# A change to a kernel

A Trainium2 kernel in raw Bass. Each change is traced through the code before it is run; then its result is given, and at the end why.

## The inputs

From the reference program:

~~~python
kernel_name = 'mk_prb_d1_jaxref_r4_6e888b'
~~~

The reference program's inputs, by name, type and shape:

~~~text
L0_attn_x: float32 [8, 1024, 256]
L0_attn_Wq: float32 [256, 256]
L0_attn_bq: float32 [256]
L0_attn_Wk: float32 [256, 256]
L0_attn_bk: float32 [256]
L0_attn_Wv: float32 [256, 256]
L0_attn_bv: float32 [256]
L0_attn_Wo: float32 [256, 256]
L0_attn_bo: float32 [256]
L0_ffn_Wg: float32 [256, 8]
L0_ffn_W1: float32 [8, 256, 352]
L0_ffn_W2: float32 [8, 256, 352]
L0_ffn_W3: float32 [8, 352, 256]
L0_ffn_Ws1: float32 [256, 704]
L0_ffn_Ws2: float32 [256, 704]
L0_ffn_Ws3: float32 [704, 256]
~~~

## The kernel

This version passes the check below. Parts that the changes do not touch are left out, as marked.

~~~python
from contextlib import ExitStack
import numpy as np
import concourse.bass as bass
from concourse import mybir
F32 = mybir.dt.float32
F32R = mybir.dt.float32r
I32 = mybir.dt.int32
ALU = mybir.AluOpType
ACT = mybir.ActivationFunctionType
AX = mybir.AxisListType
P = 128
NB, S, D = 8, 1024, 256
N = NB * S
NH, HD = 16, 16
NE, HE = 8, 352
HC = ((0, 128), (128, 128), (256, 96))
GT = 512
NG = N // GT
NT = N // P
BT = 256
NBLK = (2 * N - NE) // BT + NE
NSLOT = NBLK * BT
NCMP = N // BT
NPAIR = NB * NH // 2
NUP = 3 * NBLK
RAW = 4 * HE + 3 * D
W2_AT, W3_AT = 2 * HE, 4 * HE
PIECES = ((0, W2_AT), (W2_AT, W3_AT), (W3_AT, RAW))
SX = 2 * D
SHARED = (((0, SX), (SX, 2 * SX), (2 * SX, 3 * SX)), ((0, SX), (SX, 2 * SX), (2 * SX, 3 * SX)),
          ((0, 4 * P), (4 * P, 6 * P), (6 * P, 10 * P)))
SHARED_LOADS = (3, 3, 7)
SCALE = float(HD) ** -0.5
EPS = 1e-5
FIRST = 5
PAIR_AT = (2, 6, 11, 13)
V_AT = 10
NPAD = 8
UNITS = (1, 5), (1, 3, 5, 7), (1, 2, 3, 5, 6, 7), (1, 3)
MAX_BANKS = (2, 3, 7)
CUTS = (0, 352, 672, 2 * 512)
ORDER = "SuSuSuPSuSuSuPSuSuP"
FIRST_STEP = "SuSuSuLSuSuLSuSuLSu"
DOUBLE = (2, 6, 10, 14)
KMAX, KEXP = 52, 54
NPT = 8
SCAT_AT = 26
SEMS = (
    "c_ident c_bor c_wq c_wk c_wv c_w c_ali c_one c_pad c_r x0 x1 x2 x3 xn0 xn1 xn2 qh0 qh1 ql0 ql1 vs0 vs1 op0 op1 op2 op3 md0 md1 mx0 mx1 "
    "vst asd sdw asb ox0 ox1 zero wd xg0 xg1 sc0 sc1 wb0 wb1 wb2 xs0 xs1 xs2 xs3 yr0 yr1 xr0 xr1 oro ga0 ga1 ga2 ga3 res "
    "xt qkmm vmm mxmm smm pv obmm rtmm sct gmm up down sdn "
    "wsplh woh xh qkh vev exp acc1 rte rtc wsh sch sg hh yev och "
    "wspll bq wol ob st ag ve norm xl qkl mxred m16 mtr rcp rt rtw wslv scl hf hl ocl s1 gf fin "
    "nhalf rstd lgc pad vcp ones zmem mng mnh mnl nrm rg rtd rtm rtp rtb rts wslp xb ya"
).split()
class Turn:
    def __init__(self, e, sem):
        self.e, self.sem, self.seen = e, sem, {}
    def wait_ge(self, name, value):
        if value > self.seen.get(name, 0):
            self.seen[name] = value
            self.e.wait_ge(self.sem[name], value)
class Order:
    def run(self):
        self.begin()
        self.stats(0, 0)
        self.stats(0, 1)
        for half in range(2):
            self.norm(0, half)
        self.split_weights()
        self.columns(0)
        self.stats(1, 0)
        self.stats(1, 1)
        self.split_wo()
        self.pad(0)
        self.stats(2, 0)
        for half in range(2):
            self.norm(1, half)
        self.stats(2, 1)
        n = 0
        rows0 = 0
        for g in range(NG):
            if g + 3 < NG:
                self.stats(g + 3, 0)
            if g + 2 < NG:
                self.norm(g + 2, 0)
            if 0 < g and g + 1 < NG:
                self.columns(g + 1)
            self.pad(g + 1)
            if g == 0:
                self.ones_rows()
            for o in range(8 if g < NG - 1 else 5):
                if o < 4:
                    self.project_qk(g, o)
                else:
                    self.project_v(g, o - 4)
                if o == 4 and g == 0:
                    self.columns(1)
                if o == 7 and g == 0:
                    self.output_bias()
                if o == 1 and g + 2 < NG:
                    self.norm(g + 2, 1)
                if o == 3 and g + 3 < NG:
                    self.stats(g + 3, 1)
                if o == 3:
                    self.store_qk(g)
                if g >= FIRST and o in UNITS[max(g - NG + 4, 0)]:
                    for i in range(2):
                        self.max_unit(n, MAX_BANKS[n % 3])
                        n += 1
            if g < NG - 1:
                self.finish_v(g)
            if 0 <= g - V_AT < 2:
                self.load_v(0, g - V_AT)
                self.spread_v(0, g - V_AT)
            if rows0 == 1:
                self.place_rows(0)
            if rows0 or n >= 36:
                rows0 += 1
                if rows0 == 1:
                    self.max_rows(0)
            for r in range(4):
                if 0 <= g - PAIR_AT[r] < 2:
                    for i in range(2):
                        self.load_pair(r, 2 * (g - PAIR_AT[r]) + i)
        for s in range(8 * NPAIR):
            n = self.attention(s, n)
            if s % 8 == 0 and NPAIR - 5 <= s // 8 < NPAIR - 2:
                self.gather_weights(s // 8 - NPAIR + 5)
                self.load_slots(s // 8 - NPAIR + 5)
            if s == 8 * NPAIR - 8:
                self.load_slots(3)
            if s >= 8 * NPAIR - 8 and s % 8 in (2, 4, 6):
                self.split_block(0, s % 8 // 2 - 1)
        self.slot_columns(0)
        for s in range(8 * NPAIR, 8 * NPAIR + 2):
            n = self.attention(s, n)
        self.block_up(0, 0)
        self.split_block(1, 0)
        for b in range(NBLK):
            if b:
                self.block_up(b, 0)
            if b < NBLK - 1:
                self.slot_columns(b + 1)
            self.block_up(b, 1)
            if b == 0:
                self.heads(NPAIR - 1, 1)
            if b:
                self.block_down(b - 1)
            if b == NBLK - 1:
                self.group_columns(0)
            self.block_up(b, 2)
            if b + 3 <= NBLK + 2:
                self.gather_weights(b + 3)
            if b + 4 < NBLK:
                self.load_slots(b + 4)
            if b < 2:
                self.heads(NPAIR - 1, b + 2)
            if b == NBLK - 2:
                self.load_rows(0)
                self.load_rows(1)
                self.load_o(0)
                self.load_res(0)
        self.shared_up(0, 0)
        self.block_down(NBLK - 1)
        for x in (1, 2):
            for i in range(3):
                self.split_block(NBLK + x, i)
        for j in range(4):
            self.gather_rows(0, j)
        for g in range(NG + 1):
            if 0 < g < NG:
                self.shared_up(g, 0)
            if g >= 1:
                self.shared_down(g - 1)
            if g < NG:
                self.shared_up(g, 1)
                self.o_columns(g)
                self.shared_up(g, 2)
            if 1 <= g < NG:
                self.load_res(g)
                for j in range(4):
                    self.gather_rows(g, j)
            if g < NG:
                if g + 1 < NG:
                    self.load_o(g + 1)
                self.shared_up(g, 3)
                if g + 1 < NG:
                    self.group_columns(g + 1)
                self.shared_up(g, 4)
                self.shared_up(g, 5)
                if g + 2 < NG:
                    self.load_rows(g + 2)
        self.end()
    def attention(self, s, n):
        r, kc = divmod(s, 8)
        if s % 2 == 0:
            i = v = last = 0
            for c in FIRST_STEP if s == 0 else ORDER:
                if c == "L":
                    last += 1
                    self.project_v(NG - 1, last)
                elif c == "S":
                    if r < NPAIR:
                        self.scores(r, kc + i // 4, i // 2 % 2, i % 2)
                    i += 1
                elif c == "u":
                    if n < 32 * NPAIR:
                        self.max_unit(n)
                        n += 1
                else:
                    if v == 0 and kc == 4 and r + 1 < NPAIR:
                        self.max_rows(r + 1)
                    if s >= 2:
                        self.values(*divmod(s - 2, 8), v)
                    v += 1
            if s == 0:
                self.finish_v(NG - 1)
                self.begin_heads()
            if kc == 0:
                self.next_pair(r)
            elif kc == 6 and r + 1 < NPAIR:
                self.place_rows(r + 1)
            if kc >= 4 and r >= 1:
                self.heads(r - 1, kc // 2 - 1)
        if r % 2 == 0 and r // 2 < NE and kc == 1:
            self.pack_expert(r // 2)
        if s % 2 and s // 2 < NBLK:
            self.clear_slots(s // 2, 32 * r + 4 * kc)
        g, half = divmod(r - SCAT_AT, 2)
        if 0 <= g < NG and kc % 2:
            self.scatter_rows(g, 4 * half + kc // 2, 32 * r + 4 * kc)
        if kc == 3 and half == 0 and 0 <= g + 1 < NG:
            self.load_group(g + 1)
        if r % 8 in (3, 5) and r < NPAIR - 8:
            if kc == 1:
                self.load_v(r // 8 + 1, r % 8 // 4)
            elif kc == 7:
                self.spread_v(r // 8 + 1, r % 8 // 4)
        if s % 4 == 3:
            self.route(s // 4)
        return n
    def next_pair(self, r):
        if r >= 1:
            self.heads(r - 1, 0)
        for i in range(4):
            if 1 <= r and r + 3 < NPAIR:
                self.load_pair(r + 3, i)
        if r >= 2:
            self.heads(r - 2, 3)
    def begin(self): pass
    def stats(self, g, half): pass
    def split_weights(self): pass
    def norm(self, g, half): pass
    def columns(self, g): pass
    def split_wo(self): pass
    def pad(self, i): pass
    def ones_rows(self): pass
    def project_qk(self, g, o): pass
    def project_v(self, g, j): pass
    def output_bias(self): pass
    def store_qk(self, g): pass
    def finish_v(self, g): pass
    def max_unit(self, n, bank=None): pass
    def max_rows(self, r): pass
    def place_rows(self, r): pass
    def load_v(self, b, f): pass
    def spread_v(self, b, f): pass
    def load_pair(self, r, i): pass
    def begin_heads(self): pass
    def scores(self, r, kc, hh, half): pass
    def values(self, r, kc, v): pass
    def heads(self, r, i): pass
    def pack_expert(self, e): pass
    def clear_slots(self, b, n): pass
    def load_group(self, g): pass
    def scatter_rows(self, g, i, n): pass
    def route(self, i): pass
    def gather_weights(self, b): pass
    def load_slots(self, b): pass
    def split_block(self, b, i): pass
    def slot_columns(self, b): pass
    def block_up(self, b, hc): pass
    def block_down(self, b): pass
    def group_columns(self, g): pass
    def load_rows(self, g): pass
    def load_o(self, g): pass
    def load_res(self, g): pass
    def shared_up(self, g, j): pass
    def shared_down(self, g): pass
    def gather_rows(self, g, j): pass
    def o_columns(self, g): pass
    def end(self): pass
class Ring(Order):
    def __init__(self):
        self.turns = []
        self.run()
    def max_unit(self, n, bank=None):
        if bank is None:
            self.turns.append(("max", n))
    def route(self, i):
        if i == 15:
            self.turns += [("count", 0), ("count", 1)]
    def bank(self, what, i):
        return 4 + self.turns.index((what, i)) % 4
def rows(w):
    return w.rearrange("(c p) n -> p c n", p=P)
def unit(n):
    r, u = divmod(n, 32)
    if r < 2:
        return r, 1 - u % 2, u // 4, u // 2 % 2
    return r, 1 - u // 2 % 2, u // 4, u % 2
def up_index(g, j):
    return NUP + 6 * g + j
def pieces(b):
    return PIECES if b < NBLK else SHARED[b - NBLK]
def loads(b):
    return 16 * (b // 3 + 1) if b < NBLK else 16 * (b // 3 + SHARED_LOADS[b - NBLK])
def build(nc, t, out):
    ctx = ExitStack()
    with ctx:
        sem = {n: ctx.enter_context(nc.semaphore("s_" + n)) for n in SEMS}
        def sbuf(stack, name, shape, dt=F32):
            return stack.enter_context(nc.sbuf_tensor(name, shape, dt))
        def dram(name, shape):
            return nc.dram_tensor(name, shape, F32).ap()
        ps = ctx.enter_context(nc.psum_tensor("ps", [P, 8, 512], F32))
# ... lines 328 to 360 left out
        OPS = sbuf(ctx, "OPS", [P, 12 * S], F32R)
        QO = OPS[:, 0:4 * S].rearrange("p (k n) -> p k n", k=4)
        KO = OPS[:, 4 * S:8 * S].rearrange("p (k n) -> p k n", k=4)
        VB = sbuf(ctx, "VB", [P, 8 * S])
        vb = VB[:, :].rearrange("p (b c n) -> p b c n", b=2, c=8)
        A = ExitStack()
# ... lines 367 to 371 left out
        xt = sbuf(A, "xt", [P, 4, 4, D])
        stats = sbuf(A, "stats", [P, 2, 4, 6])
        mv = sbuf(A, "mv", [P, 2, 4, 2])
        veps = sbuf(A, "veps", [P, 2, 4])
        rstd = sbuf(A, "rstd", [P, 2, 4])
        xn = sbuf(A, "xn", [P, 3, 4, D])
        XH, XL = (sbuf(A, n, [P, 2, 2, GT], F32R) for n in ("XH", "XL"))
# ... lines 379 to 384 left out
        B = ExitStack()
# ... lines 386 to 406 left out
        C = ExitStack()
        OH, OL = (sbuf(C, n, [P, 2, GT], F32R) for n in ("OH", "OL"))
        sbuf(C, "sparec", [P, 2048])
        WR = [sbuf(C, f"WR{i}c", [P, RAW]) for i in range(3)]
        WB = [sbuf(C, "WB0c", [P, 2 * RAW], F32R)]
# ... lines 412 to 414 left out
        CH = OPS[:, 8192:10240].rearrange("p (b c n) -> p b c n", b=2, c=2)
        CL = OPS[:, 10240:12288].rearrange("p (b c n) -> p b c n", b=2, c=2)
        HH = OPS[:, 0:4096].rearrange("p (s n) -> p s n", s=8)
        HL = OPS[:, 4096:8192].rearrange("p (s n) -> p s n", s=8)
# ... lines 419 to 426 left out
        def pt(n):
            s = n % NPT
            return pta[:, s, :] if s < NPT // 2 else ptb[:, s - NPT // 2, :]
        def xslot(b):
            return xr[:, b // 2 % 2, 2 * (b % 2):2 * (b % 2) + 2, :]
        def over_tiles(a):
            return a.rearrange("p (u e) -> p u e", u=1).broadcast_to([P, NT, NE])
        def over_experts(a):
            return a.rearrange("p (n u) -> p n u", u=1).broadcast_to([P, NT, NE])
        def projections_over(w):
            w.wait_ge("lgc", NG)
            w.wait_ge("vmm", 4 * NG)
            w.wait_ge("wol", 1)
            for k in range(2):
                w.wait_ge(f"qh{k}", 16 * NG // 2)
                w.wait_ge(f"ql{k}", 16 * NG // 2)
                w.wait_ge(f"vs{k}", 16 * NG // 2)
            for k in range(3):
                w.wait_ge(f"xn{k}", 16 * len(range(k, NG, 3)))
        def attention_over(w):
            for k in range(2):
                w.wait_ge(f"ox{k}", 16 * NPAIR // 2)
            w.wait_ge("acc1", NPAIR)
            w.wait_ge("vcp", 2 * NB)
        class Tensor(Order):
            def __init__(self, e):
                self.e, self.w = e, Turn(e, sem)
            def mm(self, o, l, r, start, stop):
                return self.e.matmul(o, l, r, start=start, stop=stop)
            def mm3(self, o, ks, start=True, stop=True):
                n = 3 * len(ks)
                i = 0
                for lh, ll, rh, rl in ks:
                    for l, r in ((ll, rh), (lh, rl), (lh, rh)):
                        last = self.mm(o, l, r, start and i == 0, stop and i == n - 1)
                        i += 1
                return last
            def turn(self, o, in_):
                return self.e.transpose(o, in_, ident[:, :])
            def columns(self, g):
                w = self.w
                w.wait_ge("c_ident", 16)
                w.wait_ge("norm", 2 * g + 2)
                w.wait_ge("xh", g)
                w.wait_ge("xl", g)
                for c in range(2):
                    for j in range(4):
                        last = self.turn(ps[:, c, j * P:(j + 1) * P], xn[:, g % 3, j, c * P:(c + 1) * P])
                last.then_inc(sem["xt"], 1)
            def project_bank(self, i):
                g, o = divmod(i - 3, 8)
                if i >= 3 and o < 4:
                    self.w.wait_ge("qkh", 4 * g + o + 1)
                    self.w.wait_ge("qkl", 4 * g + o + 1)
                elif i >= 3:
                    self.w.wait_ge("vev", 4 * g + o - 3)
                return 4 + i % 3
            def project_qk(self, g, o):
                k, c0 = g % 2, (o % 2) * P
                self.w.wait_ge("xh", g + 1)
                self.w.wait_ge("xl", g + 1)
                self.w.wait_ge("wspll", 3)
                bank = self.project_bank(8 * g + o)
                self.mm3(ps[:, bank, :], [(Wqk["h"][:, o // 2, c, c0:c0 + P], Wqk["l"][:, o // 2, c, c0:c0 + P],
                                           XH[:, k, c, :], XL[:, k, c, :]) for c in range(2)]).then_inc(sem["qkmm"], 1)
            def project_v(self, g, j):
                k = g % 2
                if g < NG - 1 or j == 0:
                    bank = self.project_bank(8 * g + 4 + j)
                else:
                    bank = 3
                    self.w.wait_ge("mxred", ring.turns[0][1])
                    self.w.wait_ge("vev", 4 * g + j)
                self.mm3(ps[:, bank, 0:D + NE], [(XH[:, k, c, j * P:(j + 1) * P], XL[:, k, c, j * P:(j + 1) * P],
                                                  Wv["h"][:, c, :], Wv["l"][:, c, :])
                                                 for c in range(2)]).then_inc(sem["vmm"], 1)
            def output_bias(self):
                self.w.wait_ge("c_w", 64)
                for c in range(2):
                    q = self.mm(ps[:, 3, 0:D], bvc[:, c:c + 1].broadcast_to([P, P]), Wost[:, c, :], c == 0, c == 1)
                q.then_inc(sem["obmm"], 1)
# ... lines 508 to 522 left out
            def max_unit(self, n, bank=None):
                r, hh, i, half = unit(n)
                k, h0 = r % 4, 64 * hh
                self.w.wait_ge(f"op{k}", 256 * (r // 4 + 1))
                if bank is None:
                    bank = self.ring_bank("max", n)
                else:
                    self.w.wait_ge("mxred", n - 2)
                self.mm(ps[:, bank, :], QO[h0:h0 + KMAX, k, i * P:(i + 1) * P],
                        KO[h0:h0 + KMAX, k, half * GT:(half + 1) * GT], True, True).then_inc(sem["mxmm"], 1)
            def scores(self, r, kc, hh, half):
                k, h0, n = r % 4, 64 * hh, 32 * r + 4 * kc + 2 * hh + half
                self.w.wait_ge(f"op{k}", 256 * (r // 4 + 1))
                self.w.wait_ge(f"mx{r % 2}", 32 * (r // 2 + 1))
                if n < 3:
                    self.w.wait_ge("xh", NG)
                    self.w.wait_ge("xl", NG)
                if n == 2:
                    self.w.wait_ge("mxred", ring.turns[0][1])
                self.w.wait_ge("exp", n - 2)
                self.mm(ps[:, n % 3, :], KO[h0:h0 + KEXP, k, kc * P:(kc + 1) * P],
                        QO[h0:h0 + KEXP, k, half * GT:(half + 1) * GT], True, True).then_inc(sem["smm"], 1)
            def values(self, r, kc, v):
                b, j = divmod(r, NH // 2)
                for c in range(kc, kc + 2):
# ... lines 548 to 556 left out
                    for hh in range(2):
                        for half in range(2):
                            g4 = 2 * hh + half
                            done = self.mm(ps[32 * g4:32 * g4 + 32, 3, at],
                                           vb[:, b % 2, c, 32 * (2 * j + hh):32 * (2 * j + hh) + 32],
                                           pt(n + hh)[:, half * GT:(half + 1) * GT][:, at], c == 0 and v == 0,
                                           c == 7 and v == 2)
                    if at.stop == GT:
                        done.then_inc(sem["pv"], 1)
            def route(self, i):
                if i != 15:
                    return
                flat = rt["eq"][:, :, :].rearrange("p n e -> p (n e)")
                self.w.wait_ge("rtm", 1)
                self.w.wait_ge("c_r", 32)
                self.w.wait_ge("ones", 1)
                b0 = self.ring_bank("count", 0)
                self.mm(ps[:, b0, :], tri[:, :], flat, True, True)
                b1 = self.ring_bank("count", 1)
                self.mm(ps[:, b1, :], onesm[:, :], flat, True, True).then_inc(sem["rtmm"], 1)
            def slot_columns(self, b):
                k = b % 2
                self.w.wait_ge(f"xs{b % 4}", 16 * (b // 4 + 1))
                if b < 2:
                    self.w.wait_ge("exp", 32 * NPAIR)
                self.w.wait_ge("sch", b - 1)
                self.w.wait_ge("scl", b - 1)
                for c in range(2):
                    for j in range(2):
                        q = self.turn(ps[:, k, (2 * c + j) * P:(2 * c + j + 1) * P], xslot(b)[:, j, c * P:(c + 1) * P])
                q.then_inc(sem["sct"], 1)
            def operands(self, xh, xl, wt, at, hn):
                return [(wt[:, at + c * HE:at + c * HE + hn], wt[:, RAW + at + c * HE:RAW + at + c * HE + hn],
                         xh[:, c, :], xl[:, c, :]) for c in range(2)]
# ... lines 591 to 622 left out
            def group_columns(self, g):
                b = NBLK + g
                self.w.wait_ge(f"xr{b % 2}", 16 * (g // 2 + 1))
                self.w.wait_ge("sch", b)
                self.w.wait_ge("scl", b)
                self.w.wait_ge("och", g)
                self.w.wait_ge("ocl", g)
                for c in range(2):
                    for j in range(4):
                        q = self.turn(ps[:, c, j * P:(j + 1) * P], xr[:, b % 2, j, c * P:(c + 1) * P])
                q.then_inc(sem["sct"], 1)
# ... lines 634 to 654 left out
            def shared_operands(self, xh, xl, wt, at, step):
                return [(wt[:, at + c * step:at + c * step + P], wt[:, RAW + at + c * step:RAW + at + c * step + P],
                         xh[:, c, :], xl[:, c, :]) for c in range(2)]
# ... lines 658 to 684 left out
        class Scalar(Order):
            def __init__(self, e):
                self.e, self.w = e, Turn(e, sem)
            def begin(self):
                e = self.e
                e.dma_start(Wst[:, 0, :, :], rows(t["Wq"])).then_inc(sem["c_wq"], 16)
                e.dma_start(Wst[:, 1, :, :], rows(t["Wk"])).then_inc(sem["c_wk"], 16)
                e.dma_start(Wvst[:, :, 0:D], rows(t["Wv"])).then_inc(sem["c_wv"], 16)
                e.dma_start(Wvst[:, :, D:D + NE], rows(t["Wg"])).then_inc(sem["c_wv"], 16)
            def split_weights(self):
                e = self.e
                self.w.wait_ge("c_wq", 16)
                e.activation(Wqk["h"][:, 0, :, :], Wst[:, 0, :, :], ACT.Copy, scale=SCALE).then_inc(sem["wsplh"], 1)
                self.w.wait_ge("c_wk", 16)
                e.copy(Wqk["h"][:, 1, :, :], Wst[:, 1, :, :]).then_inc(sem["wsplh"], 1)
                self.w.wait_ge("c_wv", 32)
                e.copy(Wv["h"][:, :, :], Wvst[:, :, :]).then_inc(sem["wsplh"], 1)
            def split_wo(self):
                self.w.wait_ge("c_w", 64)
                self.e.copy(WoH[:, :, :], Wost).then_inc(sem["woh"], 1)
            def columns(self, g):
                self.w.wait_ge("vmm", 4 * (g - 1))
                self.w.wait_ge("xt", g + 1)
                self.e.copy(XH[:, g % 2, :, :], ps[:, 0:2, :]).then_inc(sem["xh"], 1)
            def project_qk(self, g, o):
                k, bank = g % 2, 4 + (8 * g + o) % 3
                self.w.wait_ge("bq", 1)
                self.w.wait_ge("wol", 1)
                self.w.wait_ge(f"qh{k}", 16 * (g // 2))
                self.w.wait_ge(f"ql{k}", 16 * (g // 2))
                self.w.wait_ge("qkmm", 4 * g + o + 1)
                self.e.activation(qkH[:, k, o, :], ps[:, bank, :], ACT.Identity,
                                  bias=bqk[:, o:o + 1]).then_inc(sem["qkh"], 1)
            def project_v(self, g, j):
                k, bank = g % 2, 4 + (8 * g + 4 + j) % 3 if g < NG - 1 or j == 0 else 3
                self.w.wait_ge(f"vs{k}", 16 * (g // 2))
                self.w.wait_ge("lgc", g - 1)
                if g == 1:
                    self.w.wait_ge("obmm", 1)
                self.w.wait_ge("vmm", 4 * g + j + 1)
                self.e.copy(vs[:, k, j, :], ps[:, bank, 0:D + NE]).then_inc(sem["vev"], 1)
            def scores(self, r, kc, hh, half):
                m, n = 16 * r + 2 * kc + hh, 32 * r + 4 * kc + 2 * hh + half
                if m % NPT >= NPT // 2:
                    for k in range(2):
                        self.w.wait_ge(f"qh{k}", 16 * NG // 2)
                        self.w.wait_ge(f"ql{k}", 16 * NG // 2)
                self.w.wait_ge("pv", m // 2 - 3)
                self.w.wait_ge("smm", n + 1)
                self.e.activation(pt(m)[:, half * GT:(half + 1) * GT], ps[:, n % 3, :], ACT.Exp).then_inc(sem["exp"], 1)
            def values(self, r, kc, v):
                if kc == 6 and v == 2:
                    projections_over(self.w)
                    self.w.wait_ge(f"ox{r % 2}", 16 * (r // 2))
                    self.w.wait_ge("pv", 8 * (r + 1))
                    self.e.copy(accs[:, r % 2, :], ps[:, 3, :]).then_inc(sem["acc1"], 1)
            def route(self, i):
                if i == 11:
                    self.w.wait_ge("rtd", 1)
                    self.e.activation(rs["s"][:, :], rs["s"][:, :], ACT.Exp).then_inc(sem["rte"], 1)
                elif i == 15:
                    self.w.wait_ge("rtmm", 1)
                    for j, counts in enumerate((rt["rk"], rt["pa"])):
                        self.e.copy(counts[:, :, :].rearrange("p n e -> p (n e)"), ps[:, ring.bank("count", j), :]
                                    ).then_inc(sem["rtc"], 1)
            def split_block(self, b, i):
                if b > NBLK + 2:
                    return
                lo, hi = pieces(b)[i]
                self.w.wait_ge(f"wb{b % 3}", loads(b))
                self.w.wait_ge("down", b - 2)
                if b in (1, 2):
                    self.w.wait_ge("acc1", NPAIR)
                    self.w.wait_ge("zero", 16 * NBLK)
                    self.w.wait_ge("wd", 80 * NE)
                self.e.copy(WB[b % 3][:, lo:hi], WR[b % 3][:, lo:hi]).then_inc(sem["wsh"], 1)
            def slot_columns(self, b):
                k = b % 2
                self.w.wait_ge("up", 3 * (b - 1))
                self.w.wait_ge("sct", b + 1)
                self.e.copy(CH[:, k, :, 0:BT], ps[:, k, :].rearrange("p (c n) -> p c n", c=2)).then_inc(sem["sch"], 1)
            def block_up(self, b, hc):
                hn, n = HC[hc][1], 3 * b + hc
                s, k, bank = n % 8, n % 4, 2 + n % 4
                self.w.wait_ge("hf", n - 3)
                self.w.wait_ge("up", n + 1)
                self.e.activation(sgq[0:hn, k, :], ps[0:hn, bank, 0:BT], ACT.Silu).then_inc(sem["sg"], 1)
                if b or hc:
                    self.split_block(b + 1, hc)
                self.w.wait_ge("down", (n - 8) // 3 + 1)
                self.w.wait_ge("hf", n + 1)
                self.e.copy(HH[0:hn, s, 0:BT], hfq[0:hn, k, :]).then_inc(sem["hh"], 1)
            def block_down(self, b):
                k, bank = b % 2, 6 + b % 2
                self.w.wait_ge(f"yr{k}", 16 * (b // 2))
                self.w.wait_ge("down", b + 1)
                self.e.copy(yr[:, k, 0:2, :].rearrange("p j d -> p (j d)"), ps[:, bank, :]).then_inc(sem["yev"], 1)
            def group_columns(self, g):
                b = NBLK + g
                self.w.wait_ge("up", NUP + 6 * (g - 1) if g > 1 else 3 * (b - 1))
                self.w.wait_ge("sct", b + 1)
                self.e.copy(CH[:, b % 2, :, :], ps[:, 0:2, :]).then_inc(sem["sch"], 1)
            def o_columns(self, g):
                self.w.wait_ge("sdn", 4 * g)
                self.w.wait_ge("oro", 32 * (g + 1))
                self.e.copy(OH[:, :, :], orow[:, :, :]).then_inc(sem["och"], 1)
# ... lines 791 to 809 left out
        class Vector(Order):
            def __init__(self, e):
                self.e, self.w = e, Turn(e, sem)
            def stats(self, g, half):
                e, k = self.e, g % 2
                self.w.wait_ge(f"x{g % 4}", 16 * (g // 4 + 1))
                for j in (2 * half, 2 * half + 1):
                    q = e.bn_stats(stats[:, k, j, :], xt[:, g % 4, j, :])
                q.then_inc(sem["st"], 1)
                if half:
                    self.w.wait_ge("st", 2 * g + 2)
                    for j in range(4):
                        q = e.bn_aggr(mv[:, k, j, :], stats[:, k, j, :])
                    q.then_inc(sem["ag"], 1)
                    self.w.wait_ge("ag", g + 1)
                    e.tensor_scalar(veps[:, k, :], mv[:, k, :, 1], EPS, None, ALU.add).then_inc(sem["ve"], 1)
            def split_weights(self):
                e = self.e
                self.w.wait_ge("wsplh", 1)
                e.scalar_tensor_tensor(Wqk["l"][:, 0, :, :], Wst[:, 0, :, :], SCALE, Wqk["h"][:, 0, :, :].bitcast(F32),
                                       ALU.mult, ALU.subtract).then_inc(sem["wspll"], 1)
                self.w.wait_ge("wsplh", 2)
                e.tensor_tensor(Wqk["l"][:, 1, :, :], Wst[:, 1, :, :], Wqk["h"][:, 1, :, :].bitcast(F32),
                                ALU.subtract).then_inc(sem["wspll"], 1)
                self.w.wait_ge("wsplh", 3)
                e.tensor_tensor(Wv["l"][:, :, :], Wvst[:, :, :], Wv["h"][:, :, :].bitcast(F32),
                                ALU.subtract).then_inc(sem["wspll"], 1)
            def split_wo(self):
                e = self.e
                self.w.wait_ge("c_w", 64)
                e.tensor_scalar(bqk[:, 0:2], bqk[:, 0:2], SCALE, None, ALU.mult).then_inc(sem["bq"], 1)
                self.w.wait_ge("woh", 1)
                e.tensor_tensor(WoL[:, :, :], Wost, WoH[:, :, :].bitcast(F32), ALU.subtract).then_inc(sem["wol"], 1)
            def output_bias(self):
                self.w.wait_ge("c_bor", 16)
                self.w.wait_ge("obmm", 1)
                self.e.tensor_tensor(bor[:, :], ps[:, 3, 0:D], bor[:, :], ALU.add).then_inc(sem["ob"], 1)
            def norm(self, g, half):
                k, n = g % 2, g % 3
                self.w.wait_ge("rstd", g + 1)
                self.w.wait_ge("xt", g - 2)
                self.w.wait_ge(f"xn{n}", 16 * (g // 3))
                for j in (2 * half, 2 * half + 1):
                    q = self.e.tensor_scalar(xn[:, n, j, :], xt[:, g % 4, j, :], mv[:, k, j, 0:1],
                                             rstd[:, k, j:j + 1], ALU.subtract, ALU.mult)
                q.then_inc(sem["norm"], 1)
            def columns(self, g):
                k = g % 2
                self.w.wait_ge("vmm", 4 * (g - 1))
                self.w.wait_ge("xh", g + 1)
                self.e.tensor_tensor(XL[:, k, :, :], ps[:, 0:2, :], XH[:, k, :, :].bitcast(F32),
                                     ALU.subtract).then_inc(sem["xl"], 1)
            def project_qk(self, g, o):
                k, bank = g % 2, 4 + (8 * g + o) % 3
                self.w.wait_ge("bq", 1)
                self.w.wait_ge(f"ql{k}", 16 * (g // 2))
                self.w.wait_ge("qkh", 4 * g + o + 1)
                self.e.scalar_tensor_tensor(qkL[:, k, o, :], ps[:, bank, :], bqk[:, o:o + 1],
                                            qkH[:, k, o, :].bitcast(F32), ALU.add, ALU.subtract
                                            ).then_inc(sem["qkl"], 1)
            def max_unit(self, n, bank=None):
                u = n % 32
                r, hh, i, half = unit(n)
                bank = ring.bank("max", n) if bank is None else bank
                if u // 2 not in DOUBLE or r < 2:
                    self.w.wait_ge("mxmm", n + 1)
                    self.e.reduce_max(mx[:, r % 2, hh, i, half:half + 1], ps[:, bank, :], AX.X).then_inc(sem["mxred"], 1)
                elif half:
                    self.w.wait_ge("mxmm", n + 1)
                    self.e.reduce_max(mx[:, r % 2, hh, i, :], ps[:, bank - 1:bank + 1, :], AX.X).then_inc(sem["mxred"], 2)
                if u == 0 and r:
                    self.fold(r - 1)
                elif n == 32 * NPAIR - 1:
                    self.fold(r)
            def fold(self, r):
                self.w.wait_ge("mxred", 32 * (r + 1))
                self.w.wait_ge("mnl", r - 1)
                self.e.tensor_reduce(m16[:, r % 2, :, :], mx[:, r % 2, :, :, :], AX.X, ALU.max).then_inc(sem["m16"], 1)
            def max_rows(self, r):
                self.w.wait_ge("mnl", r + 1)
                self.w.wait_ge(f"md{r % 2}", 16 * (r // 2))
                self.e.transpose(mT[:, r % 2, :], mneg[:, r % 2, :, :, :].rearrange("p h l i -> p (h l i)")
                                 ).then_inc(sem["mtr"], 1)
# ... lines 893 to 964 left out
            def split_block(self, b, i):
# ... lines 966 to 969 left out
                self.w.wait_ge("wsh", 3 * b + i + 1)
                if b == NBLK + 2 and i == 2:
                    hi = 8 * P
                    self.e.tensor_tensor(wt[64:P, RAW + hi:RAW + hi + D], WR[b % 3][64:P, hi:hi + D],
# ... lines 974 to 977 left out
            def slot_columns(self, b):
                k = b % 2
                self.w.wait_ge("up", 3 * (b - 1))
                self.w.wait_ge("sch", b + 1)
                self.e.tensor_tensor(CL[:, k, :, 0:BT], ps[:, k, :].rearrange("p (c n) -> p c n", c=2),
                                     CH[:, k, :, 0:BT].bitcast(F32), ALU.subtract).then_inc(sem["scl"], 1)
# ... lines 984 to 997 left out
            def group_columns(self, g):
                b = NBLK + g
                self.w.wait_ge("up", NUP + 6 * (g - 1) if g > 1 else 3 * (b - 1))
                self.w.wait_ge("sch", b + 1)
                self.e.tensor_tensor(CL[:, b % 2, :, :], ps[:, 0:2, :], CH[:, b % 2, :, :].bitcast(F32),
                                     ALU.subtract).then_inc(sem["scl"], 1)
            def o_columns(self, g):
                self.w.wait_ge("sdn", 4 * g)
                self.w.wait_ge("och", g + 1)
                self.e.tensor_tensor(OL[:, :, :], orow[:, :, :], OH[:, :, :].bitcast(F32),
                                     ALU.subtract).then_inc(sem["ocl"], 1)
# ... lines 1009 to 1045 left out
            def second(self, g, j):
                i, k = 4 * g + j, g % 2
                self.w.wait_ge("s1", i + 1)
                self.e.scalar_tensor_tensor(yr[:, k, j, :], gath[:, j, 1, :], prob[:, 1, i:i + 1], yr[:, k, j, :],
                                            ALU.mult, ALU.add).then_inc(sem["gf"], 1)
        class Pool(Order):
            def __init__(self, e):
                self.e, self.w = e, Turn(e, sem)
            def begin(self):
                self.e.memset(nhalf[:, :], -0.5).then_inc(sem["nhalf"], 1)
                self.e.dma_start(Oned[:, :], t["c_one"]).then_inc(sem["c_one"], 16)
                self.e.dma_start(Alid[:, :, :, :], t["c_alibi"]).then_inc(sem["c_ali"], 16)
            def ones_rows(self):
                self.w.wait_ge("c_one", 16)
                for i in range(2):
                    self.e.dma_start(QO[64 * i + 48:64 * i + 50, :, :].bitcast(F32).rearrange("l k n -> l (k n)"),
                                     Oned[0:2, :]).then_inc(sem["c_pad"], 16)
                    self.e.dma_start(KO[64 * i + 50:64 * i + 54, :, :].bitcast(F32).rearrange("l k n -> l (k n)"),
                                     Oned[0:4, :]).then_inc(sem["c_pad"], 16)
            def stats(self, g, half):
                if half:
                    k = g % 2
                    self.w.wait_ge("nhalf", 1)
                    self.w.wait_ge("ve", g + 1)
                    self.e.tensor_tensor(rstd[:, k, :], veps[:, k, :], nhalf[:, :], ALU.pow).then_inc(sem["rstd"], 1)
            def pad(self, i):
                if i >= NPAD:
                    return
                self.w.wait_ge("rstd", min(i + 2, NG))
                self.e.memset(vb.rearrange("p b c (h d) -> p (b c) h d", d=32)[:, 2 * i:2 * i + 2, :, HD:32], 1.0
                              ).then_inc(sem["pad"], 1)
            def finish_v(self, g):
                e, k = self.e, g % 2
                self.w.wait_ge("vev", 4 * g + 4)
                e.tensor_copy(Lg[:, 4 * g:4 * g + 4, :], vs[:, k, :, D:D + NE]).then_inc(sem["lgc"], 1)
            def load_v(self, b, f):
                i = 2 * b + f
                self.w.wait_ge("vcp", i)
                self.w.wait_ge(f"vs{f}", 16 * (b + 1))
                self.e.dma_start(vst[:, :, :], v_rows[b, f]).then_inc(sem["vst"], 16)
            def spread_v(self, b, f):
                i = 2 * b + f
                self.w.wait_ge("pad", NPAD)
                self.w.wait_ge("pv", 64 * (b - 1))
                self.w.wait_ge("vst", 16 * (i + 1))
                self.e.tensor_copy(vb[:, b % 2, 4 * f:4 * f + 4, :].rearrange("p c (h d) -> p c h d", d=32)[:, :, :, 0:HD],
                                   vst[:, :, :].rearrange("p c (h d) -> p c h d", d=HD)).then_inc(sem["vcp"], 1)
            def begin_heads(self):
                e = self.e
                projections_over(self.w)
                e.dma_start(tri[:, :], t["c_tri"]).then_inc(sem["c_r"], 16)
                e.dma_start(crow[:, :], t["c_row"]).then_inc(sem["c_r"], 16)
                e.memset(onesm[:, :], 1.0).then_inc(sem["ones"], 1)
                e.memset(mone[:, :], -1.0).then_inc(sem["ones"], 1)
                e.memset(zero[:, :], 0.0).then_inc(sem["zmem"], 1)
            def max_unit(self, n, bank=None):
                e = self.e
                r, u = divmod(n, 32)
                k2 = r % 2
                if u == 31:
                    self.w.wait_ge("m16", r + 1)
                    e.tensor_scalar(m16[:, k2, :, :], m16[:, k2, :, :], -1.0, None, ALU.mult).then_inc(sem["mng"], 1)
                    self.w.wait_ge("mtr", r - 1)
                    self.w.wait_ge("mng", r + 1)
                    e.tensor_copy(mneg[:, k2, :, 0, :].bitcast(F32R), m16[:, k2, :, :]).then_inc(sem["mnh"], 1)
                    self.w.wait_ge("mnh", r + 1)
                    e.tensor_tensor(mneg[:, k2, :, 1, :], m16[:, k2, :, :], mneg[:, k2, :, 0, :], ALU.subtract
                                    ).then_inc(sem["mnl"], 1)
            def heads(self, r, i):
                if i == 1:
                    self.w.wait_ge("ones", 2)
                    self.w.wait_ge("asd", 16 * (r + 1))
                    self.e.tensor_tensor(sq[:, :], sq[:, :], mone[:, :], ALU.pow).then_inc(sem["rcp"], 1)
                if i != 3:
                    return
                self.w.wait_ge("asb", 16 * (r + 1))
                self.e.tensor_tensor(accs[:, r % 2, :], accs[:, r % 2, :], asum[:, :], ALU.mult
                                     ).then_inc(sem["nrm"], 1)
            def pack_expert(self, x):
                e = self.e
                w1, w2, w3 = t["W1"][x], t["W2"][x], t["W3"][x]
                d = Wd[x * P:(x + 1) * P, :]
                e.dma_start(d[:, 0:W2_AT].rearrange("p (c n) -> p c n", c=2), rows(w1)).then_inc(sem["wd"], 16)
                e.dma_start(d[:, W2_AT:W3_AT].rearrange("p (c n) -> p c n", c=2), rows(w2)).then_inc(sem["wd"], 16)
                e.dma_start(d[:, W3_AT:W3_AT + 2 * D].rearrange("p (c n) -> p c n", c=2), rows(w3[0:2 * P, :])
                            ).then_inc(sem["wd"], 16)
                e.dma_start(d[0:96, W3_AT + 2 * D:RAW], w3[2 * P:HE, :]).then_inc(sem["wd"], 16)
                self.w.wait_ge("zmem", 1)
                e.dma_start(d[96:P, W3_AT + 2 * D:RAW], zero[0:32, :]).then_inc(sem["wd"], 16)
# ... lines 1135 to 1186 left out
            def add_shifted(self, level, n, a, b, done):
                e, sh = self.e, 1 << level
                if level % 2:
                    a, b = b, a
                self.w.wait_ge("rg", done + 2 * level)
                e.tensor_copy(b[:, 0:sh], a[:, 0:sh]).then_inc(sem["rg"], 1)
                e.tensor_tensor(b[:, sh:n], a[:, sh:n], a[:, 0:n - sh], ALU.add).then_inc(sem["rg"], 1)
            def clear_slots(self, b, n):
                self.w.wait_ge("zmem", 1)
                if n > 0:
                    self.w.wait_ge("smm", n)
                self.e.dma_start(Xs[b * BT:(b + 1) * BT, :].rearrange("(p j) d -> p j d", p=P),
                                 zero[:, :].rearrange("p (u d) -> p u d", u=1).broadcast_to([P, 2, D])
                                 ).then_inc(sem["zero"], 16)
            def load_group(self, g):
                k = g % 2
                self.w.wait_ge(f"sc{k}", 128 * (g // 2))
                self.e.dma_start(xr[:, k, :, :], xn_v[g]).then_inc(sem[f"xg{k}"], 16)
            def scatter_rows(self, g, i, n):
                e, k = self.e, g % 2
                self.w.wait_ge("rts", 2)
                self.w.wait_ge("zero", 16 * NBLK)
                self.w.wait_ge(f"xg{k}", 16 * (g // 2 + 1))
                self.w.wait_ge("smm", n)
                j, c = divmod(i, 2)
                e.indirect_dma_start(
                    Xs[:, :], bass.IndirectOffsetOnAxis(ap=slot[:, c, 4 * g + j:4 * g + j + 1], axis=0),
                    xr[:, k, j, :], None).then_inc(sem[f"sc{k}"], 16)
# ... lines 1215 to 1243 left out
            def split_block(self, b, i):
                if b > NBLK + 2 or i != 0:
                    return
                lo, hi = pieces(b)[0]
                wt = WB[b % 3]
                self.w.wait_ge("wsh", 3 * b + 1)
                self.e.tensor_tensor(wt[:, RAW + lo:RAW + hi], WR[b % 3][:, lo:hi], wt[:, lo:hi].bitcast(F32),
                                     ALU.subtract).then_inc(sem["wslp"], 1)
            def block_up(self, b, hc):
                if b or hc:
                    self.split_block(b + 1, hc)
            def gather_rows(self, g, j):
                i = 4 * g + j
                self.w.wait_ge("yr0", 16 * ((NBLK + 1) // 2))
                self.w.wait_ge("yr1", 16 * (NBLK // 2))
                self.w.wait_ge("rtp", 1)
                self.w.wait_ge("gf", i - 3)
                if i == 0:
                    attention_over(self.w)
                for c in range(2):
                    self.e.indirect_dma_start(gath[:, j, c, :], None, Ys[:, :],
                                              bass.IndirectOffsetOnAxis(ap=slot[:, c, i:i + 1], axis=0)
                                              ).then_inc(sem[f"ga{j}"], 16)
            def shared_down(self, g):
                e, k = self.e, g % 2
                self.w.wait_ge("ob", 1)
                self.w.wait_ge("res", 16 * (g + 1))
                self.w.wait_ge("hl", up_index(g + 1, 0))
                e.tensor_tensor(xres, xres, bor[:, :].rearrange("p (u d) -> p u d", u=1).broadcast_to([P, 4, D]),
                                ALU.add).then_inc(sem["xb"], 1)
                if g < NG - 1:
                    self.w.wait_ge("gf", 4 * g + 4)
                    self.w.wait_ge("xb", g + 1)
                    e.tensor_tensor(yr[:, k, :, :], yr[:, k, :, :], xres, ALU.add).then_inc(sem["ya"], 1)
        class Sync(Order):
            def __init__(self, e):
                self.e, self.w = e, Turn(e, sem)
            def load_x(self, g):
                self.w.wait_ge("norm", 2 * (g - 3))
                self.e.dma_start(xt[:, g % 4, :, :], x_v[g]).then_inc(sem[f"x{g % 4}"], 16)
            def begin(self):
# ... lines 1285 to 1297 left out
                e.dma_start(bor[:, :], t["bo"].rearrange("(a n) -> a n", a=1).broadcast_to([P, D])
                            ).then_inc(sem["c_bor"], 16)
            def norm(self, g, half):
                if half:
                    self.w.wait_ge("norm", 2 * g + 2)
                    self.e.dma_start(xn_v[g], xn[:, g % 3, :, :]).then_inc(sem[f"xn{g % 3}"], 16)
                    if g + 4 < NG:
                        self.load_x(g + 4)
            def store_qk(self, g):
                k = g % 2
                self.w.wait_ge("qkh", 4 * g + 4)
                self.e.dma_start(QKh[g], qkH[:, k, :, :].bitcast(F32)).then_inc(sem[f"qh{k}"], 16)
                self.w.wait_ge("qkl", 4 * g + 4)
                self.e.dma_start(QKl[g], qkL[:, k, :, :].bitcast(F32)).then_inc(sem[f"ql{k}"], 16)
            def finish_v(self, g):
                k = g % 2
                self.w.wait_ge("vev", 4 * g + 4)
                self.e.dma_start(v_v[g], vs[:, k, :, 0:D]).then_inc(sem[f"vs{k}"], 16)
# ... lines 1316 to 1338 left out
            def max_rows(self, r):
                self.w.wait_ge("mtr", r + 1)
                self.w.wait_ge(f"mx{r % 2}", 32 * (r // 2))
                self.e.dma_start(Md[r % 2].rearrange("(c b n) -> b c n", c=32, b=4), mT[:, r % 2, :]
                                 ).then_inc(sem[f"md{r % 2}"], 16)
            def place_rows(self, r):
                self.w.wait_ge(f"md{r % 2}", 16 * (r // 2 + 1))
                for hh in range(2):
                    self.e.dma_start(QO[64 * hh + 52:64 * hh + 54, r % 4, :].bitcast(F32),
                                     Md[r % 2, 16 * P * hh:16 * P * (hh + 1)].rearrange("(l n) -> l n", l=2)
                                     ).then_inc(sem[f"mx{r % 2}"], 16)
# ... lines 1350 to 1368 left out
            def load_slots(self, b):
                self.w.wait_ge("zero", 16 * NBLK)
                for k in range(2):
                    self.w.wait_ge(f"sc{k}", 64 * NG)
                self.w.wait_ge("sct", b - 3)
                self.e.dma_start(xslot(b), xs_v[b]).then_inc(sem[f"xs{b % 4}"], 16)
            def block_down(self, b):
                k = b % 2
                self.w.wait_ge("yev", b + 1)
                self.e.dma_start(ys_v[b], yr[:, k, 0:2, :]).then_inc(sem[f"yr{k}"], 16)
            def load_rows(self, g):
                k = (NBLK + g) % 2
                self.w.wait_ge("sct", NBLK + g - 1 if g >= 2 else NBLK)
                self.e.dma_start(xr[:, k, :, :], xn_v[g]).then_inc(sem[f"xr{k}"], 16)
            def load_o(self, g):
                attention_over(self.w)
                self.w.wait_ge("och", g)
                self.w.wait_ge("ocl", g)
                for c in range(2):
                    self.e.dma_start(orow[:, c, :], otd_v[g // 2, c, g % 2, :, 0:HD, :]).then_inc(sem["oro"], 16)
            def load_res(self, g):
                self.w.wait_ge("acc1", NPAIR)
                self.w.wait_ge("ya", g)
                self.e.dma_start(xres, x_v[g]).then_inc(sem["res"], 16)
            def shared_down(self, g):
                k = g % 2
                if g < NG - 1:
                    self.w.wait_ge("ya", g + 1)
                    self.e.dma_start(out_v[g], yr[:, k, :, :]).then_inc(sem[f"yr{k}"], 16)
                else:
                    for j in range(4):
                        self.w.wait_ge("fin", j + 1)
                        self.e.dma_start(out_v[g][:, j, :], yr[:, k, j, :]).then_inc(sem[f"yr{k}"], 16)
            def end(self):
                self.w.wait_ge("yr0", 16 * ((NBLK + 1) // 2 + NG // 2))
                self.w.wait_ge("yr1", 16 * (NBLK // 2 + NG // 2 + 3))
        block = ctx.enter_context(nc.Block())
        @block.tensor
        def _(e):
            Tensor(e).run()
        @block.vector
        def _(e):
            Vector(e).run()
        @block.scalar
        def _(e):
            Scalar(e).run()
        @block.gpsimd
        def _(e):
            Pool(e).run()
        @block.sync
        def _(e):
            Sync(e).run()
def constants():
    slopes = (1.0 / 2.0 ** (np.arange(NH, dtype=np.float32) / NH)).astype(np.float32)
    k = np.arange(S, dtype=np.float32).reshape(S // GT, P, GT // P).swapaxes(1, 2).reshape(S) - (S - 1)
    alibi = np.stack([slopes[:, None] * k[None, :], slopes[:, None] * -k[None, :]]).astype(np.float32)
    first = (alibi.view(np.uint32) & np.uint32(0xFFFFF000)).view(np.float32)
    alibi = np.stack([first, alibi - first], axis=2)
    tri = np.triu(np.ones((P, P), np.float32), 1)
    row = np.concatenate([8.0 - np.arange(8), float(BT) * np.arange(NCMP), np.arange(NBLK), [0.0]]).astype(np.float32)
    row = np.tile(row[None, :], (P, 1))
    row[:, -1] = np.arange(P)
    return {"c_ident": np.eye(P, dtype=np.float32), "c_one": np.ones((4, 4 * S), np.float32), "c_alibi": alibi, "c_tri": tri, "c_row": row}
_NAMES = {"L0_attn_x": "x", "L0_attn_Wq": "Wq", "L0_attn_bq": "bq", "L0_attn_Wk": "Wk", "L0_attn_bk": "bk",
# ... lines 1433 to 1435 left out
def kernel(**inputs):
# ... lines 1437 to 1442 left out
    for short, a in named.items():
        arrays[f"in_{short}"] = a
        t[short] = nc.dram_tensor(f"in_{short}", a.shape, mybir.dt.from_np(a.dtype), kind="ExternalInput").ap()
    out = nc.dram_tensor("out_0", (NB, S, D), F32, kind="ExternalOutput").ap()
# ... lines 1447 to 1450 left out
~~~

## The check

Each version is built for the chip and then run in the instruction-level simulator with its race detector on. The run must end, and the outputs must be finite and agree with the reference within bounds. A version can fail by a data race, a semaphore race, a deadlock, NaN or inf, wrong values, a read of memory that it has not written, or a refusal by the build. The simulator fills memory that was never written with NaN and refuses most reads of bytes that still belong to an earlier tile.

## Change 1, to the kernel above

~~~diff
--- before.py
+++ after.py
@@ -73,20 +73,17 @@
         self.stats(1, 1)
         self.split_wo()
         self.pad(0)
-        self.stats(2, 0)
         for half in range(2):
             self.norm(1, half)
-        self.stats(2, 1)
         n = 0
         rows0 = 0
         for g in range(NG):
-            if g + 3 < NG:
+            if 0 < g and g + 3 < NG:
                 self.stats(g + 3, 0)
-            if g + 2 < NG:
+            if 0 < g and g + 2 < NG:
                 self.norm(g + 2, 0)
             if 0 < g and g + 1 < NG:
                 self.columns(g + 1)
-            self.pad(g + 1)
             if g == 0:
                 self.ones_rows()
             for o in range(8 if g < NG - 1 else 5):
@@ -98,9 +95,14 @@
                     self.columns(1)
                 if o == 7 and g == 0:
                     self.output_bias()
-                if o == 1 and g + 2 < NG:
+                if g == 0 and o in (1, 2):
+                    self.stats(2, o - 1)
+                if g == 0 and o in (5, 6):
+                    self.stats(3, o - 5)
+                    self.norm(2, o - 5)
+                if o == 1 and 0 < g and g + 2 < NG:
                     self.norm(g + 2, 1)
-                if o == 3 and g + 3 < NG:
+                if o == 3 and 0 < g and g + 3 < NG:
                     self.stats(g + 3, 1)
                 if o == 3:
                     self.store_qk(g)
@@ -108,6 +110,7 @@
                     for i in range(2):
                         self.max_unit(n, MAX_BANKS[n % 3])
                         n += 1
+            self.pad(g + 1)
             if g < NG - 1:
                 self.finish_v(g)
             if 0 <= g - V_AT < 2:
~~~

### Trace

1. The diff, hunk by hunk.
   - `stats(2, 0)` and `stats(2, 1)` leave the prologue. They touch `xt[:,2]`, `stats`, `mv`, `veps` and `rstd` slot 0, and semaphores `x2`, `st`, `ag`, `ve`, `rstd`.
   - `stats(g + 3, 0)` and `norm(g + 2, 0)` at the loop head now need `0 < g`.
   - `pad(g + 1)` leaves its place before `ones_rows` (Pool memset of `vb`, semaphore `pad`).
   - For g = 0, stats(2) moves to o = 1, 2; stats(3) and norm(2) move to o = 5, 6. This touches `xn[:,2]`, `xt[:,2..3]` and `norm`.
   - The old o = 1 `norm` and o = 3 `stats` calls are limited to g > 0.
   - `pad(g + 1)` now runs after the o loop, before `finish_v`.

2. Coverage and counts. Calls to stats come out as 0, 1 in the prologue, 2 and 3 at g = 0, 4 at g = 1, and so on to 15 at g = 12. Calls to norm are 0, 1, then 2 at g = 0, 3 at g = 1, up to 15 at g = 13. Each pair (g, half) occurs once and in ascending order. `self.w.wait_ge("st", 2 * g + 2)` needs 6 for g = 2 and 8 for g = 3, which equal the increments issued by then. Pads 0 to 7 still occur once each, since `if i >= NPAD: return` drops the rest.

3. Vector order at g = 0, by hand: qk(0,0); qk(0,1), stats(2,0); qk(0,2), stats(2,1); qk(0,3); `columns(1)` at o = 4; stats(3,0), norm(2,0) at o = 5; stats(3,1), norm(2,1) at o = 6; `output_bias` at o = 7. Is norm(2,0) ahead of its statistic? It waits `rstd` >= 3. Pool adds the third increment in stats(2,1) after `ve` >= 3, which Vector raised at o = 2. The increment exists on an earlier turn of both queues, so the wait can be met and covers `mv` as well through `ag` then `ve`.

4. Slot reuse in the double-buffered statistics.
   - stats(2) writes slot 0. Its old readers on Vector are norm(0,*) and, in stats(0,1), bn_aggr and the `veps` tensor_scalar; Vector's own waits `ag` >= 1 and `st` >= 6 cover them. Pool's read of `veps[:,0]` for g = 0 ended at `rstd` 1, which norm(0) waited on.
   - stats(3,1) writes `mv` and `veps` slot 1 between norm(2,0) and norm(2,1). Those read slot 0, so no clash. The Pool read of `veps[:,1]` for g = 1 ended at `rstd` 2, observed in norm(1).
   - stats(4,0) at g = 1 writes only `stats` slot 0. stats(4,1) at o = 3 writes `mv` slot 0 after norm(2,*) read it; `veps` slot 0 was released at `rstd` 3, observed by norm(2).
   - Pool rewrites `rstd[:,1]` for g = 3 after `ve` >= 4, raised by a Vector instruction later in the strict FIFO than norm(1). For g = 4, `ve` >= 5 comes after norm(2) and norm(3).

5. The input ring `xt`. stats(2) and stats(3) wait `x2` and `x3` >= 16. Those loads belong to Sync `begin`, partly left out; `load_x(g + 4)` issued from norm(g) shows that groups 0 to 3 must be loaded there, and it is unchanged. Does a load overwrite `xt[:,2]` before stats(2) reads it? Group 6 is the next user, and `load_x` waits `norm` >= 6, which follows norm(2,1), later than both stats(2). Group 5 writes slot 1 after `norm` >= 4; stats(1) and norm(1) are complete by then. Losing stats(2,0) from ahead of norm(1) weakens only what `norm` 3 and 4 say about slot 2, which group 5 does not touch. Group 7 waits `norm` 8, after stats(3).

6. The ring `xn`. norm(2) writes slot 2 for the first time. norm(3,0) at g = 1 writes slot 0 and waits `xt` >= 1 and `xn0` >= 16: columns(0) on Tensor and the Sync store from norm(0,1), both issued in the prologue. Tensor's columns(2) at g = 1 waits `norm` >= 6, supplied at g = 0, o = 6, before any Vector wait of g = 1.

7. Could g = 0 lock? Sync now meets `store_qk(0)` (wait `qkh` 4, `qkl` 4) before norm(2,1). Vector raises `qkl` 4 at o = 3, waiting on nothing that Sync's norm(2) supplies; its x2 load was issued in `begin`. Then at o = 6 the store waits `norm` 6, which Vector gives. On Tensor, o = 3 uses bank 7 % 3 style rotation: `project_bank(3)` waits `qkh` and `qkl` 1, bank 4; `project_bank(6)` waits `qkl` 4; `project_bank(7)` waits `vev` 1. Vector supplies `qkl` 2 before stats(2,0) and 3 before stats(2,1), so stats wait only on loads. Scalar's columns(1) waits `xt` 2, Tensor's waits `norm` 4 from the prologue. No cycle forms.

8. Pool order at g = 0: stats(0,1), stats(1,1), `pad(0)`, `ones_rows`, stats(2,1), stats(3,1), `pad(1)`, `finish_v(0)`. `pad(0)` needs `rstd` 2, given just before. `pad(1)` needs 3 and finds 4 issued. Middle trip g = 3: `pad(4)` needs 6, and stats(6,1) at o = 3 has issued the seventh. Last trip g = 6: `pad(7)` needs 9, ten issued. None waits on later Pool work.

9. `ones_rows` formerly stood behind `rstd` >= 3 and now stands behind only `rstd` >= 2 and `c_one` 16. Were its targets protected by that? It writes rows of `QO` and `KO` in `OPS`. The views of the staging weights are in left-out lines, so placement is not visible. `rstd` 2 is still later in Vector's queue than `split_weights` and `columns(0)`. The one long-lived staging operand, `Wost`, is read by Tensor at g = 0, o = 7, after the old position of `ones_rows` too, with no wait between them; the version that passed could not have kept it under those rows. `WoH` and `WoL` are read past g = 0 as well. Nothing printed places live bytes there.

10. Delayed memsets of `vb`. Their waits are the same values, and each moved memset now also stands behind Pool's stats call in the o loop, so any staging bytes under `vb` are released no earlier. The `pad` count is waited for in `spread_v`, with `self.w.wait_ge("pad", NPAD)`, first called at g = 10; the eighth pad is at g = 6. Pool's `max_unit` begins at g = 5 and waits `m16` only at u = 31; pads 6 and 7 need `rstd` 8 and 9, already issued, so they do not hold it.

11. Same-engine read-after-write on Vector, which the Trainium skill on VectorE says a pipeline drain does not make safe: bn_stats to bn_aggr still goes through `st`, bn_aggr to tensor_scalar through `ag`, and to norm through `rstd`. `Turn.seen` skips a wait only when its value is 0 or less or a value at least as high was already waited for, and the order of values remains rising.

12. Weighing. No fault was found; counts, slots and wait chains stay consistent. The riskiest new access is the earlier `ones_rows` DMA into `OPS`, ordered by `self.w.wait_ge("rstd", min(i + 2, NG))` of `pad(0)`; next is the later stats(2,1), closed by norm's `self.w.wait_ge("rstd", g + 1)`. The forecast is a pass, with the left-out buffer views as remaining doubt.

Verdict before the run: it passes the check (chance of passing: 92 in 100).

### Result

The version passed the check. It also gave the right result on a Trainium2 chip.

## Why change 1 passed

A near version deadlocked:

~~~text
DeadlockException: Deadlock detected!
simulate(): machine quiescent with 22 timeline(s) still parked — deadlock:
  core 0 I-136: parked on SemWait { wait: SyncWait { sync_type: semaphore, id: 195, ant_name: Some("s_norm"), wait_mode: sem_ge_imm, wait_value: Some(6), wait_reg: None }, receive_overhead_ns: 12 }
  core 0 I-22057: parked on SemWait { wait: SyncWait { sync_type: semaphore, id: 213, ant_name: Some("s_rstd"), wait_mode: sem_ge_imm, wait_value: Some(3), wait_reg: None }, receive_overhead_ns: 7 }
[cut]
~~~

From that version to this one:

~~~diff
--- before.py
+++ after.py
@@ -85,5 +85,4 @@
             if 0 < g and g + 1 < NG:
                 self.columns(g + 1)
-            self.pad(g + 1)
             if g == 0:
                 self.ones_rows()
@@ -112,4 +111,5 @@
                         self.max_unit(n, MAX_BANKS[n % 3])
                         n += 1
+            self.pad(g + 1)
             if g < NG - 1:
                 self.finish_v(g)
~~~

The easiest place to break was Pool's own queue at g = 0. `pad(1)` waits `self.w.wait_ge("rstd", min(i + 2, NG))`, which is `rstd` >= 3. The third increment comes from Pool itself, in `stats(2, 1)`, which this change moves from the prologue to o = 2.

The near version kept `self.pad(g + 1)` ahead of the o loop. Pool then reached the wait for 3 with only two increments issued. The instruction that would raise it stood behind that wait in the same queue. Its message fits: I-22057 is parked on `s_rstd` for 3, likely Pool's pad or Vector's `norm(2, 0)`, and I-136 on `s_norm` for 6, likely Sync's store for group 2 or Tensor's `columns(2)`. Both candidates for the `s_norm` wait are downstream of `norm(2, *)`, which needs `rstd` 3. The message names no engine.

In this version the call stands after the o loop. Pool has by then issued stats(2,1) and stats(3,1), so `pad(1)` needs 3 of 4. In the kernel before the change, stats(2,1) in the prologue already came ahead of `pad(1)`.

The deciding rule comes from the code: an engine's program cannot pass a wait whose only remaining increment lies later in that same program. The pass on the chip is this version's; the near version on a chip is not run.

The trace in hindsight. The forecast was right. Step 8 decided it: "`pad(1)` needs 3 and finds 4 issued" and "None waits on later Pool work". Step 7 has two false phrases. "o = 3 uses bank 7 % 3 style rotation": the index is 3, and 4 + 3 % 3 gives bank 4. "so stats wait only on loads": the second half also waits `st` and `ag`, which Vector's earlier instructions raise; no cycle follows. Steps 5 and 9 rested partly on left-out lines, the loads in Sync `begin` and the placement of the staging views. The simulator pass shows no race from the earlier `ones_rows` there, and the chip run gave the right result.

To carry over. When a producer call is moved later in a schedule shared by all engines, list each engine's calls in the new order and check that no wait on that engine precedes the increment it alone supplies.
